# A change to a kernel

A Trainium2 kernel in raw Bass. Each change is traced through the code before it is run; then its result is given, and at the end why.

## The inputs

From the reference program:

~~~python
kernel_name = 'mk_adj_preln_d1_adj_1024_567e30'
_drawn_inputs = setup_inputs
def setup_inputs(seed: int = 0):
    np.random.seed(seed)
    _w = jnp.asarray
    def _rec_inputs():
        import jax
        import jax.numpy as jnp
        _gk = jax.random.key(seed)
        x = -0.0003929 + 0.9999 * jax.random.normal(jax.random.fold_in(_gk, 1), (32, 512, 1024), jnp.float32)
        _a = jax.random.bernoulli(jax.random.fold_in(_gk, 2), 0.0625, (512, 512))
        _a = jnp.logical_or(_a, jnp.swapaxes(_a, -1, -2))
        _a = jnp.logical_or(_a, jnp.eye(512, dtype=bool))
        _af = _a.astype(jnp.float32)
        _af = _af * jax.random.uniform(jax.random.fold_in(_gk, 3), (512, 512), jnp.float32, 0.05, 0.198159)
        adj = _af
        return x, adj
    x, adj = _rec_inputs()
    def _L0_gnn_setup():
        import jax, jax.numpy as jnp
        import numpy as np
        NEG_SLOPE = 0.01
        key = jax.random.key(seed)
        k1, k2, k3, k4, k5 = jax.random.split(key, 5)
        B, C, N, O = (32, 512, 1024, 512)
        x = jax.random.normal(k1, (B, C, N), dtype=jnp.float32)
        wq = jax.random.normal(k2, (C,), dtype=jnp.float32) * (1.0 / np.sqrt(C))
        wk = jax.random.normal(k3, (C,), dtype=jnp.float32) * (1.0 / np.sqrt(C))
        wm = jax.random.normal(k4, (O, C), dtype=jnp.float32) * (1.0 / np.sqrt(C))
        bm = jax.random.normal(k5, (O,), dtype=jnp.float32) * 0.01
        return {'x': x, 'wq': wq, 'wk': wk, 'wm': wm, 'bm': bm}
    _L0_gnn_all = _L0_gnn_setup()
    _L0_gnn_in = {k: v for k, v in _L0_gnn_all.items() if k in ('wq', 'wk', 'bm', )}
    del _L0_gnn_all
    return {
        "x": x,
        "adj": adj,
        "L0_gnn_wq": _L0_gnn_in["wq"],
        "L0_gnn_wk": _L0_gnn_in["wk"],
        "L0_gnn_bm": _L0_gnn_in["bm"],
    }
def setup_inputs(seed=0):
    import zlib
    import numpy as np
    out = dict(_drawn_inputs(seed))
    spreads = {}
    factors = {'L0_gnn_wq': 8.0, 'L0_gnn_wk': 8.0, 'L0_gnn_bm': 8.0}
    for name, (base, spread) in spreads.items():
        noise = np.random.default_rng([zlib.crc32(name.encode()), seed]).standard_normal(out[name].shape)
        drawn = base * np.exp(spread * noise) if base else spread * noise
        out[name] = jnp.asarray(drawn.astype(out[name].dtype))
    for name, factor in factors.items():
        out[name] = (out[name] * factor).astype(out[name].dtype)
    return out
~~~

## The kernel

This version passes the check below. Lines that stand in the diff are not repeated here, as marked.

~~~python
import concourse.bass as bass
from concourse import mybir
from contextlib import ExitStack
def preln_graph_attention_kernel(
    nc: bass.Bass,
    x: bass.AP,
    adj: bass.AP,
    wq: bass.AP,
    wk: bass.AP,
    bm: bass.AP,
    out: bass.AP,
):
    f32, f16, bf16, u32 = mybir.dt.float32, mybir.dt.float16, mybir.dt.bfloat16, mybir.dt.uint32
    ALU = mybir.AluOpType
    ACT = mybir.ActivationFunctionType
    AX = mybir.AxisListType
    NB, C, N = x.shape
    O = adj.shape[0]
    P = 128
    CT, OT, NT = C // P, O // P, N // P
    MH = 512
    HALVES = N // MH
    GROUPS = HALVES * OT
    XS = 3
    OB = 4
    WC = O + 2
    WB = WC // 2
    EPS = 1e-5
    SLOPE = 0.01
    ATT_SCALE = 2.0 ** 15
    Z_CAP = 80.0
    MIN_SCALE = 2.0 ** -120
    EXPONENT_BITS = 0x7F800000
    q_dram = nc.dram_tensor("q_row", [N], f32).ap()
    ab_dram = nc.dram_tensor("ab_rows", [2, N], f32).ap()
    ctx = ExitStack()
    with ctx:
        def sb(name, shape, dt):
            return ctx.enter_context(nc.sbuf_tensor(name, shape, dt))
        def sem(name):
            return ctx.enter_context(nc.semaphore(name))
# ... lines 42 to 59 stand in the diff
        rs1 = sb("rs1", [P, CT], f32)
# ... lines 61 to 67 stand in the diff
        e_col = sb("e_col", [P, 2, NT], f32)
        den = sb("den", [P, NT], f32)
        rden = sb("rden", [P, NT], f32)
        ab_col = sb("ab_col", [P, 2, NT], f32)
# ... lines 72 to 78 stand in the diff
        at = 2 * OT * C + 2 * C
        ident = prep[:, at:at + P]
        qk_w = prep[:, at + P:at + P + 2 * CT].rearrange("p (j c) -> p j c", j=2)
        qk_ws = prep[:, at + P + 8:at + P + 8 + 2 * CT].rearrange("p (j c) -> p j c", j=2)
        amax = prep[:, at + P + 16:at + P + 22]
# ... lines 84 to 94 stand in the diff
        s_wT = sem("adj_transposed")
        s_whi = sem("w_hi_ready")
        s_w_ready = sem("w_ready")
        s_stats = sem("stats_ready")
        s_mv = sem("mean_var_ready")
        s_rs = sem("rstd_step")
        s_rstd = sem("rstd_ready")
        s_xn = sem("xn_ready")
        s_hhi = sem("h_hi_ready")
        s_h = sem("h_ready")
        s_ydone = sem("y_done")
        s_yhi = sem("y_hi_ready")
        s_y = sem("y_ready")
        s_qk = sem("qk_ready")
        s_qout = sem("q_in_dram")
        s_qbc = sem("q_spread")
        s_qmax = sem("qmax_step")
        s_z = sem("z_step")
        s_e = sem("e_ready")
        s_den = sem("den_ready")
        s_rden = sem("rden_ready")
        s_ab = sem("ab_ready")
        s_about = sem("ab_in_dram")
        s_abbc = sem("ab_spread")
        s_a = sem("att_a_ready")
        s_af = sem("att_f_ready")
# ... lines 121 to 166 stand in the diff
                    sp.dma_start(ab_dram.rearrange("j (p t) -> p j t", t=NT), ab_col[:, :, :]).then_inc(s_about, 16)
                    sp.wait_ge(s_about, (s + 2) * 16)
# ... lines 169 to 181 stand in the diff
        @block.gpsimd
# ... lines 183 to 313 stand in the diff
            step.then_inc(s_prep, 1)
            dve.wait_ge(s_prep, 1)
            nc.vector.tensor_scalar(amax_g, amax, MIN_SCALE, None, ALU.max).then_inc(s_prep, 1)
            dve.wait_ge(s_prep, 2)
            nc.vector.tensor_scalar(pow2.bitcast(u32), amax_g.bitcast(u32), EXPONENT_BITS, None,
                                    ALU.bitwise_and).then_inc(s_prep, 1)
            dve.wait_ge(s_prep, 3)
            nc.vector.reciprocal(inv2, pow2).then_inc(s_prep, 1)
            nc.vector.tensor_scalar(out_scale[:, :], pow2[:, 0:OT], 1.0 / ATT_SCALE, None, ALU.mult)
            nc.vector.tensor_copy(qk_scale[:, :], pow2[:, OT:OT + 2])
            dve.wait_ge(s_prep, 4)
            for o in range(OT):
                nc.vector.tensor_scalar(adj_s[:, o, :], adj_f[:, o, :], inv2[:, o:o + 1], None, ALU.mult)
            for j in range(2):
                step = nc.vector.tensor_scalar(qk_ws[:, j, :], qk_w[:, j, :], inv2[:, OT + j:OT + j + 1], None,
# ... lines 329 to 446 stand in the diff
            pe.wait_ge(s_ident, 2)
            pe.wait_ge(s_prep, 5)
            for c in range(CT):
# ... lines 450 to 487 stand in the diff
def kernel(**inputs):
    import numpy as _np
    import concourse.bacc as _bacc
    from concourse import mybir as _mybir
    from concourse.bass_utils import run_bass_kernel_spmd as _run
    nc = _bacc.Bacc("TRN2", target_bir_lowering=False, num_devices=1)
    arrays, args = {}, []
    for name in _INS:
        a = _np.ascontiguousarray(inputs[name])
        arrays[f"in_{name}_dram"] = a
        args.append(nc.dram_tensor(f"in_{name}_dram", a.shape, _mybir.dt.from_np(a.dtype), kind="ExternalInput").ap())
    shape = _np.shape(inputs['x'])
    args.append(nc.dram_tensor("out_0_dram", shape, _mybir.dt.float32, kind="ExternalOutput").ap())
    preln_graph_attention_kernel(nc, *args)
    r = _run(nc, [arrays], core_ids=[0])
    return r.results[0]["out_0_dram"]
~~~

## The check

Each version is built for the chip and then run in the instruction-level simulator with its race detector on. The run must end, and the outputs must be finite and agree with the reference within bounds. A version can fail by a data race, a semaphore race, a deadlock, NaN or inf, wrong values, a read of memory that it has not written, or a refusal by the build. The simulator fills memory that was never written with NaN and refuses most reads of bytes that still belong to an earlier tile. The race detector takes semaphore waits and drains, with what follows from them, as order. Queue order serves between TensorE's matmuls and transposes, except in the row-tile case below; on another engine it does not order a compute instruction's write after an earlier compute instruction's read, whatever the distance. It also counts as data races, when nothing orders them, two engines on one PSUM bank and 32-partition quadrant, reads included; two matmuls from different row tiles of one tiling mode into one bank and quadrant; and two Pool instructions in which different Q7 cores both read or both write the same 16 partitions, the cores being counted from each operand's start partition. A wait on an engine's compute instruction covers its earlier compute instructions. Most reads of SBUF or PSUM bytes last written under another tensor's name are refused, padding included.

## Change 1, to the kernel above

~~~diff
--- before.py
+++ after.py
@@ -42,18 +42,18 @@
         x_sb = sb("x_sb", [P, XS, CT, N], f32)
         h_sb = sb("h_sb", [P, 2, CT, N], f16)
         y_sb = sb("y_sb", [P, 2, 2, NT, WC], f16)
-        att_sb = sb("att_sb", [P, 2, HALVES, 2, NT, MH], f16)
+        att_sb = sb("att_sb", [P, 2, 2, NT, N], f16)
         w_sb = sb("w_sb", [P, 2, CT, WC], f16)
         rows = sb("rows", [P, 2, N], f32)
         xn = sb("xn", [P, 2, N], f32)
-        att_a = sb("att_a", [P, 2, MH], f32)
-        att_f = sb("att_f", [P, 2, MH], f32)
-        relu_out = sb("relu_out", [P, 2, MH], f32)
+        att_a = sb("att_a", [P, 2, N], f32)
+        att_f = sb("att_f", [P, 2, N], f32)
         unused = sb("unused", [P, 2, N], bf16)
         stats = sb("stats", [P, CT, 2, 6], f32)
         mean_var = sb("mean_var", [P, CT, 2], f32)
         var_eps = sb("var_eps", [P, CT], f32)
         minus_half = sb("minus_half", [P, CT], f32)
+        minus_one = sb("minus_one", [P, CT], f32)
         three_halves = sb("three_halves", [P, CT], f32)
         eps = sb("eps", [P, CT], f32)
         rs0 = sb("rs0", [P, CT], f32)
@@ -61,7 +61,8 @@
         rs2 = sb("rs2", [P, CT], f32)
         rs3 = sb("rs3", [P, CT], f32)
         rstd = sb("rstd", [P, CT], f32)
-        qk_col = sb("qk_col", [P, 2, NT], f32)
+        shift = sb("shift", [P, CT], f32)
+        qk_col = sb("qk_col", [P, 2, 2, NT], f32)
         qmax = sb("qmax", [P, 3], f32)
         z_col = sb("z_col", [P, 2, NT], f32)
         r_col = sb("r_col", [P, NT], f32)
@@ -72,7 +73,7 @@
         bias = sb("bias", [P, OT], f32)
         out_scale = sb("out_scale", [P, OT], f32)
         qk_scale = sb("qk_scale", [P, 2], f32)
-        prep = att_sb[:, :, :, :, :, :].rearrange("p a b c d e -> p (a b c d e)").bitcast(f32)
+        prep = att_sb[:, 0, :, :, :].rearrange("p a t m -> p (a t m)").bitcast(f32)
         adj_f = prep[:, 0:OT * C].rearrange("p (o c) -> p o c", o=OT)
         adj_s = prep[:, OT * C:2 * OT * C].rearrange("p (o c) -> p o c", o=OT)
         qk_all = prep[:, 2 * OT * C:2 * OT * C + 2 * C].rearrange("p (j c) -> p j c", j=2)
@@ -84,11 +85,13 @@
         amax_g = prep[:, at + P + 24:at + P + 30]
         pow2 = prep[:, at + P + 32:at + P + 38]
         inv2 = prep[:, at + P + 40:at + P + 46]
+        h_one = att_sb[:, 1, :, 0:CT, :]
         psY = ctx.enter_context(nc.psum_tensor("psY", [P, 2, 2, 512], f32))
         psO = ctx.enter_context(nc.psum_tensor("psO", [P, OB, MH], f32))
         x_loaded = [[sem(f"x_loaded{o}_{p}") for p in range(2)] for o in range(CT)]
         x_stored = [sem(f"x_stored{o}") for o in range(OT)]
-        s_w = sem("weights_loaded")
+        s_adj = [sem(f"adj_loaded{o}") for o in range(OT)]
+        s_w = sem("vectors_loaded")
         s_prep = sem("prep_step")
         s_ident = sem("ident_ready")
         s_const = sem("const_ready")
@@ -121,46 +124,58 @@
         s_ahi = sem("att_hi_ready")
         s_att = sem("att_ready")
         s_odone = sem("out_done")
-        s_relu = sem("out_bank_free")
-        s_added = sem("relu_out_free")
+        s_relu = sem("relu_ready")
+        s_added = sem("residual_added")
         block = ctx.enter_context(nc.Block())
         def slots(eng, slot):
-            slot(-1, 1)
-            with eng.Fori(0, (NB - 2) // 2) as i:
+            for s in (-1, 0, 1):
+                slot(s, s % 2)
+            with eng.Fori(0, (NB - 4) // 2) as i:
                 for par in range(2):
-                    slot(eng.snap(2 * i + par), par)
-            slot(NB - 2, 0)
-            slot(NB - 1, 1)
-        def last(s):
+                    slot(eng.snap(2 * i + (2 + par)), par)
+            for s in (NB - 2, NB - 1):
+                slot(s, s % 2)
+        def ahead(s):
             return NB - 1 - s if isinstance(s, int) else 2
-        def x_tile(eng, b, o, lo=0, hi=N):
+        def is_slot(s, *which):
+            return isinstance(s, int) and s in which
+        def tiles_before(b):
+            return 0 if is_slot(b, 0, 1) else NT // 2
+        def x_tile(b, o, lo=0, hi=N):
             if isinstance(b, int):
                 return x_sb[:, b % XS, o, lo:hi]
             return x_sb[:, bass.ds(b, 1), o, lo:hi]
         def x_slot(eng, b):
             return b if isinstance(b, int) else eng.snap(b % XS)
+        def h_of(b):
+            return h_one if is_slot(b, 1) else h_sb
+        def flat(b, ap):
+            return ap if isinstance(b, int) else ap.rearrange("p (a n) -> p a n", a=1)
         @block.sync
         def _(sp):
-            sp.dma_start(adj_f, adj.rearrange("(t p) c -> p t c", p=P)).then_inc(s_w, 16)
-            for j, w in enumerate((wq, wk)):
-                sp.dma_start(qk_all[:, j, :], w.rearrange("(a c) -> a c", a=1).broadcast_to([P, C])).then_inc(s_w, 16)
-            def load_x(b, par, need_store):
+            for o in range(OT):
+                sp.dma_start(adj_f[:, o, :], adj[o * P:(o + 1) * P, :]).then_inc(s_adj[o], 16)
+            def load_x(b, par, stored):
+                xs = x_slot(sp, b)
                 for o in range(CT):
-                    if need_store is not None:
-                        sp.wait_ge(x_stored[o], need_store)
+                    if not is_slot(b, 0, 1, 2):
+                        sp.wait_ge(x_stored[o], stored)
                     src = x[b, o * P:(o + 1) * P, :] if isinstance(b, int) else \
                         x[bass.ds(b, 1), o * P:(o + 1) * P, :].rearrange("b p n -> p b n")
-                    sp.dma_start(x_tile(sp, x_slot(sp, b), o), src).then_inc(x_loaded[o][par], 16)
-            load_x(0, 0, None)
-            load_x(1, 1, None)
+                    sp.dma_start(x_tile(xs, o), src).then_inc(x_loaded[o][par], 16)
+            load_x(0, 0, 0)
+            load_x(1, 1, 0)
             def slot(s, par):
-                if last(s) >= 2 and not (isinstance(s, int) and s < 0):
+                xs = None if is_slot(s, -1) else x_slot(sp, s)
+                if ahead(s) >= 2 and not is_slot(s, -1):
                     load_x(s + 2, par, s * 16)
-                if last(s) >= 1:
+                if ahead(s) >= 1:
                     sp.wait_ge(s_qk, s + 2)
-                    sp.dma_start(q_dram.rearrange("(p t) -> p t", t=NT), qk_col[:, 0, :]).then_inc(s_qout, 16)
+                    sp.dma_start(q_dram.rearrange("(p t) -> p t", t=NT), qk_col[:, 1 - par, 0, :]).then_inc(s_qout, 16)
+                    if not is_slot(s, -1):
+                        sp.wait_ge(s_att, (s + 1) * NT)
+                        sp.nop(nofuse=True)
                     sp.wait_ge(s_qout, (s + 2) * 16)
-                    sp.wait_ge(s_att, (s + 1) * 2 * NT)
                     sp.dma_start(rows[:, 0, :], q_dram.rearrange("(a n) -> a n", a=1).broadcast_to([P, N]))\
                       .then_inc(s_qbc, 16)
                     sp.wait_ge(s_ab, s + 2)
@@ -169,13 +184,12 @@
                     sp.dma_start(rows[:, :, :],
                                  ab_dram.rearrange("(a j) n -> a j n", a=1).broadcast_to([P, 2, N]))\
                       .then_inc(s_abbc, 16)
-                if not (isinstance(s, int) and s < 0):
-                    xs = x_slot(sp, s)
+                if not is_slot(s, -1):
                     for o in range(OT):
-                        sp.wait_ge(s_added, s * GROUPS + (2 + GROUPS - OT + o + 1))
+                        sp.wait_ge(s_added, s * GROUPS + (CT + GROUPS - OT + o + 1))
                         dst = out[s, o * P:(o + 1) * P, :] if isinstance(s, int) else \
                             out[bass.ds(s, 1), o * P:(o + 1) * P, :].rearrange("b p n -> p b n")
-                        sp.dma_start(dst, x_tile(sp, xs, o)).then_inc(x_stored[o], 16)
+                        sp.dma_start(dst, x_tile(xs, o)).then_inc(x_stored[o], 16)
             slots(sp, slot)
             for o in range(OT):
                 sp.wait_ge(x_stored[o], 16 * NB)
@@ -183,131 +197,177 @@
         def _(pool):
             nc.gpsimd.memset(ident, 0.0).then_inc(s_ident, 1)
             nc.gpsimd.memset(minus_half[:, :], -0.5)
+            nc.gpsimd.memset(minus_one[:, :], -1.0)
             nc.gpsimd.memset(three_halves[:, :], 1.5)
             nc.gpsimd.memset(eps[:, :], EPS).then_inc(s_const, 1)
-            nc.gpsimd.memset(relu_out[:, 0, :], 0.0).then_inc(s_added, 1)
-            nc.gpsimd.memset(relu_out[:, 1, :], 0.0).then_inc(s_added, 1)
             pool.wait_ge(s_ident, 1)
             nc.gpsimd.affine_select(out=ident, in_=ident, compare_op=ALU.not_equal, fill=1.0, base=0,
                                     pattern=[[-1, P]], channel_multiplier=1).then_inc(s_ident, 1)
             pool.wait_ge(s_const, 1)
             def inverse_root(b):
+                STEPS = 8
                 pool.wait_ge(s_mv, b + 1)
                 nc.gpsimd.tensor_tensor(var_eps[:, :], mean_var[:, :, 1], eps[:, :], ALU.add).then_inc(s_rs, 1)
-                pool.wait_ge(s_rs, b * 6 + 1)
+                pool.wait_ge(s_rs, b * STEPS + 1)
                 nc.gpsimd.tensor_tensor(rs0[:, :], var_eps[:, :], minus_half[:, :], ALU.pow).then_inc(s_rs, 1)
-                pool.wait_ge(s_rs, b * 6 + 2)
+                pool.wait_ge(s_rs, b * STEPS + 2)
                 nc.gpsimd.tensor_tensor(rs1[:, :], var_eps[:, :], rs0[:, :], ALU.mult).then_inc(s_rs, 1)
-                pool.wait_ge(s_rs, b * 6 + 3)
+                pool.wait_ge(s_rs, b * STEPS + 3)
                 nc.gpsimd.tensor_tensor(rs2[:, :], rs1[:, :], rs0[:, :], ALU.mult).then_inc(s_rs, 1)
-                pool.wait_ge(s_rs, b * 6 + 4)
+                pool.wait_ge(s_rs, b * STEPS + 4)
                 nc.gpsimd.tensor_tensor(rs3[:, :], rs2[:, :], minus_half[:, :], ALU.mult).then_inc(s_rs, 1)
-                pool.wait_ge(s_rs, b * 6 + 5)
+                pool.wait_ge(s_rs, b * STEPS + 5)
                 nc.gpsimd.tensor_tensor(rs1[:, :], rs3[:, :], three_halves[:, :], ALU.add).then_inc(s_rs, 1)
-                pool.wait_ge(s_rs, b * 6 + 6)
-                nc.gpsimd.tensor_tensor(rstd[:, :], rs1[:, :], rs0[:, :], ALU.mult).then_inc(s_rstd, 1)
+                pool.wait_ge(s_rs, b * STEPS + 6)
+                nc.gpsimd.tensor_tensor(rstd[:, :], rs1[:, :], rs0[:, :], ALU.mult).then_inc(s_rs, 1)
+                pool.wait_ge(s_rs, b * STEPS + 7)
+                nc.gpsimd.tensor_tensor(rs3[:, :], mean_var[:, :, 0], rstd[:, :], ALU.mult).then_inc(s_rs, 1)
+                pool.wait_ge(s_rs, b * STEPS + 8)
+                nc.gpsimd.tensor_tensor(shift[:, :], rs3[:, :], minus_one[:, :], ALU.mult).then_inc(s_rstd, 1)
             inverse_root(0)
             def slot(s, par):
-                if last(s) >= 2:
+                if ahead(s) >= 2:
                     inverse_root(s + 2)
-                if isinstance(s, int) and s < 0:
-                    return
-                xs = x_slot(pool, s)
-                for g in range(GROUPS):
-                    half, o = divmod(g, OT)
-                    pool.wait_ge(s_relu, s * GROUPS + (CT + g + 1))
-                    xt = x_tile(pool, xs, o, half * MH, (half + 1) * MH)
-                    nc.gpsimd.tensor_tensor(xt, xt, relu_out[:, g % 2, :], ALU.add).then_inc(s_added, 1)
             slots(pool, slot)
         @block.scalar
         def _(act):
-            act.dma_start(bias[:, :], bm.rearrange("(t p) -> p t", p=P), allow_slow_non_contiguous=True).then_inc(s_w, 16)
+            for j, w in enumerate((wq, wk)):
+                act.dma_start(qk_all[:, j, :], w.rearrange("(a c) -> a c", a=1).broadcast_to([P, C])).then_inc(s_w, 16)
             for j, w in enumerate((wq, wk)):
                 act.dma_start(qk_w[:, j, :], w.rearrange("(t p) -> p t", p=P), allow_slow_non_contiguous=True)\
                    .then_inc(s_w, 16)
+            act.dma_start(bias[:, :], bm.rearrange("(t p) -> p t", p=P), allow_slow_non_contiguous=True)\
+               .then_inc(s_w, 16)
             for c in range(CT):
-                act.wait_ge(s_wT, c + 1)
+                act.wait_ge(s_wT, CT)
                 nc.scalar.activation(w_sb[:, 0, c, 0:O], psO[:, c, :], ACT.Copy).then_inc(s_whi, 1)
-            def h_hi(b, o):
-                act.wait_ge(s_xn, b * CT + (o + 1))
-                nc.scalar.activation(h_sb[:, 0, o, :], xn[:, o % 2, :], ACT.Relu).then_inc(s_hhi, 1)
-            def exps(b):
+            def h_hi(b, o, xs):
+                if o == 0:
+                    act.wait_ge(s_rstd, b + 1)
+                if not is_slot(b, 0, 1):
+                    act.wait_ge(s_h, b * CT + (o - 1))
+                    nc.scalar.activation(flat(b, xn[:, o % 2, :]), x_tile(xs, o), ACT.Identity,
+                                         bias=shift[:, o:o + 1], scale=rstd[:, o:o + 1]).then_inc(s_xn, 1)
+                nc.scalar.activation(flat(b, h_of(b)[:, 0, o, :]), x_tile(xs, o), ACT.Relu,
+                                     bias=shift[:, o:o + 1], scale=rstd[:, o:o + 1]).then_inc(s_hhi, 1)
+            def exps(b, par):
+                q = qk_col[:, par, 0, :]
                 act.wait_ge(s_z, b * 2 + 2)
+                nc.scalar.activation(rows[:, 1, :], rows[:, 0, :], ACT.Exp, bias=qmax[:, 2:3], scale=SLOPE)
                 nc.scalar.activation(r_col[:, :], z_col[:, 1, :], ACT.Exp)
-                nc.scalar.activation(e_col[:, 0, :], qk_col[:, 0, :], ACT.Exp, bias=qmax[:, 1:2])
-                nc.scalar.activation(e_col[:, 1, :], qk_col[:, 0, :], ACT.Exp, bias=qmax[:, 2:3], scale=SLOPE)
-                nc.scalar.activation(rows[:, 1, :], rows[:, 0, :], ACT.Exp, bias=qmax[:, 2:3], scale=SLOPE)
                 nc.scalar.activation(rows[:, 0, :], rows[:, 0, :], ACT.Exp, bias=qmax[:, 1:2]).then_inc(s_e, 1)
-            def a_part(b, half, t):
-                i = half * NT + t
-                if isinstance(b, int) and b == 0 and i < 2:
-                    pass
-                else:
-                    act.wait_ge(s_af, b * 2 * NT + (i - 1))
+                nc.scalar.activation(e_col[:, 0, :], q, ACT.Exp, bias=qmax[:, 1:2])
+                nc.scalar.activation(e_col[:, 1, :], q, ACT.Exp, bias=qmax[:, 2:3], scale=SLOPE).then_inc(s_e, 1)
+            def att_a_part(b, par, t):
                 if t == 0:
+                    act.wait_ge(s_e, b * 2 + 2)
                     act.wait_ge(s_abbc, b * 16 + 16)
-                nc.scalar.activation(att_a[:, i % 2, :], rows[:, 0, half * MH:(half + 1) * MH], ACT.Copy,
+                if not (is_slot(b, 0) and t < 2):
+                    act.wait_ge(s_af, b * NT + (t - 1))
+                nc.scalar.activation(att_a[:, t % 2, :], rows[:, 0, :], ACT.Copy,
                                      scale=e_col[:, 0, t:t + 1]).then_inc(s_a, 1)
-            def att_hi(b, par, half, t):
-                i = half * NT + t
-                act.wait_ge(s_af, b * 2 * NT + (i + 1))
-                nc.scalar.activation(att_sb[:, par, half, 0, t, :], att_f[:, i % 2, :], ACT.Copy)\
-                  .then_inc(s_ahi, 1)
+            def att_hi(b, par, t):
+                act.wait_ge(s_af, b * NT + (t + 1))
+                nc.scalar.activation(att_sb[:, par, 0, t, :], att_f[:, t % 2, :], ACT.Copy).then_inc(s_ahi, 1)
+            def att_steps(b, par, lo, hi):
+                for t in range(lo, hi, 2):
+                    for step in (att_a_part, att_hi):
+                        for u in (t, t + 1):
+                            step(b, par, u)
+                            yield
             def y_hi(b, par, t):
                 act.wait_ge(s_ydone, b * NT + (t + 1))
                 nc.scalar.activation(y_sb[:, par, 0, t, :].rearrange("p (j c) -> p j c", j=2),
                                      psY[:, t % 2, :, 0:WB], ACT.Copy).then_inc(s_yhi, 1)
             def relu(s, g):
                 act.wait_ge(s_odone, s * GROUPS + (g + 1))
-                act.wait_ge(s_added, s * GROUPS + (g + 1))
-                nc.scalar.activation(relu_out[:, g % 2, :], psO[:, g % OB, :], ACT.Relu,
+                nc.scalar.activation(psO[:, g % OB, :], psO[:, g % OB, :], ACT.Relu,
                                      bias=bias[:, g % OT:g % OT + 1],
                                      scale=out_scale[:, g % OT:g % OT + 1]).then_inc(s_relu, 1)
             for o in range(CT):
-                h_hi(0, o)
+                h_hi(0, o, 0)
             def slot(s, par):
-                first = isinstance(s, int) and s < 0
-                for t in range(0, NT, 2):
-                    if not first:
-                        a_part(s, 1, t)
-                        a_part(s, 1, t + 1)
-                        att_hi(s, par, 1, t)
-                    if last(s) >= 1:
-                        y_hi(s + 1, 1 - par, t)
-                    if not first:
-                        att_hi(s, par, 1, t + 1)
-                    if last(s) >= 1:
-                        y_hi(s + 1, 1 - par, t + 1)
-                if last(s) >= 1:
-                    exps(s + 1)
-                if not first:
-                    for g in range(3):
+                if is_slot(s, -1):
+                    for t in range(NT):
+                        y_hi(0, 0, t)
+                        if t >= 4:
+                            h_hi(1, t - 4, 1)
+                    return
+                steps = att_steps(s, par, tiles_before(s), NT)
+                for t in range(NT if ahead(s) >= 1 else 0):
+                    if is_slot(s, 0) and t == 2:
+                        exps(0, 0)
+                    if not is_slot(s, 0):
+                        next(steps, None)
+                        if tiles_before(s) == 0:
+                            next(steps, None)
+                    y_hi(s + 1, 1 - par, t)
+                for _ in steps:
+                    pass
+                xs = x_slot(act, s + 2) if ahead(s) >= 2 else None
+                relu(s, 0)
+                if is_slot(s, 0):
+                    for g in (1, 2, 3):
                         relu(s, g)
-                if last(s) >= 2:
                     for o in range(CT):
-                        h_hi(s + 2, o)
-                if not first:
-                    for g in range(3, 5):
-                        relu(s, g)
-                if last(s) >= 1:
-                    for t in range(0, NT, 2):
-                        a_part(s + 1, 0, t)
-                        a_part(s + 1, 0, t + 1)
-                        att_hi(s + 1, 1 - par, 0, t)
-                        att_hi(s + 1, 1 - par, 0, t + 1)
-                        if t == 4 and not first:
-                            relu(s, 5)
-                elif not first:
+                        h_hi(2, o, xs)
+                    relu(s, 4)
+                    exps(1, 1)
+                else:
+                    if ahead(s) >= 1:
+                        exps(s + 1, 1 - par)
+                    relu(s, 1)
+                    if ahead(s) >= 2:
+                        h_hi(s + 2, 0, xs)
+                        h_hi(s + 2, 1, xs)
+                    relu(s, 2)
+                    if ahead(s) >= 2:
+                        h_hi(s + 2, 2, xs)
+                        h_hi(s + 2, 3, xs)
+                    relu(s, 3)
+                    relu(s, 4)
+                if ahead(s) >= 1:
+                    steps = att_steps(s + 1, 1 - par, 0, tiles_before(s + 1))
+                    for _ in range(4):
+                        next(steps, None)
                     relu(s, 5)
-                if not first:
-                    relu(s, 6)
-                    relu(s, 7)
+                    for _ in steps:
+                        pass
+                else:
+                    relu(s, 5)
+                relu(s, 6)
+                relu(s, 7)
             slots(act, slot)
         @block.vector
         def _(dve):
-            dve.wait_ge(s_w, 16 * 6)
+            def layer_stats(b, par, o, xs):
+                dve.wait_ge(x_loaded[o][par], b * 8 + (16 - 8 * par))
+                for j in range(2):
+                    step = nc.vector.bn_stats(stats[:, o, j, :], x_tile(xs, o, j * 512, (j + 1) * 512))
+                if o < CT - 1:
+                    return
+                step.then_inc(s_stats, 1)
+                dve.wait_ge(s_stats, b + 1)
+                dve.nop(nofuse=True)
+                for o in range(CT):
+                    step = nc.vector.bn_aggr(mean_var[:, o, :], stats[:, o, :, :].rearrange("p a b -> p (a b)"))
+                step.then_inc(s_mv, 1)
+            def layer_norm(b, o):
+                if o == 0:
+                    dve.wait_ge(s_rstd, b + 1)
+                if not (b == 0 and o < 2):
+                    dve.wait_ge(s_h, b * CT + (o - 1))
+                nc.vector.tensor_scalar(xn[:, o % 2, :], x_tile(b, o), mean_var[:, o, 0:1], rstd[:, o:o + 1],
+                                        ALU.subtract, ALU.mult).then_inc(s_xn, 1)
+            def h_lo(b, o):
+                dve.wait_ge(s_xn, b * CT + (o + 1))
+                dve.wait_ge(s_hhi, b * CT + (o + 1))
+                nc.vector.scalar_tensor_tensor(h_of(b)[:, 1, o, :], xn[:, o % 2, :], 0.0,
+                                               h_of(b)[:, 0, o, :], ALU.max, ALU.subtract).then_inc(s_h, 1)
             for o in range(OT):
+                dve.wait_ge(s_adj[o], 16)
                 nc.vector.reduce_max(amax[:, o:o + 1], adj_f[:, o, :], AX.X, apply_absolute_value=True)
+            dve.wait_ge(s_w, 16 * 5)
             for j in range(2):
                 step = nc.vector.reduce_max(amax[:, OT + j:OT + j + 1], qk_all[:, j, :], AX.X,
                                             apply_absolute_value=True)
@@ -329,118 +389,156 @@
                                                ALU.mult)
             step.then_inc(s_prep, 1)
             dve.wait_ge(s_prep, 5)
-            nc.vector.tensor_copy(w_sb[:, 0, :, O:WC].rearrange("p c j -> p j c"), qk_ws).then_inc(s_prep, 1)
+            w_vec = [w_sb[:, i, :, O:WC].rearrange("p c j -> p j c") for i in range(2)]
+            nc.vector.tensor_copy(w_vec[0], qk_ws).then_inc(s_prep, 1)
+            layer_stats(0, 0, 0, 0)
             dve.wait_ge(s_prep, 6)
-            nc.vector.tensor_tensor(w_sb[:, 1, :, O:WC].rearrange("p c j -> p j c"), qk_ws,
-                                    w_sb[:, 0, :, O:WC].rearrange("p c j -> p j c"), ALU.subtract)
+            nc.vector.tensor_tensor(w_vec[1], qk_ws, w_vec[0], ALU.subtract)
+            for o in range(1, CT):
+                layer_stats(0, 0, o, 0)
             for c in range(CT):
                 dve.wait_ge(s_whi, c + 1)
                 nc.vector.tensor_tensor(w_sb[:, 1, c, 0:O], psO[:, c, :], w_sb[:, 0, c, 0:O], ALU.subtract)\
-                  .then_inc(s_relu, 1)
-            def layer_stats(b, par):
-                xs = x_slot(dve, b)
-                for o in range(CT):
-                    dve.wait_ge(x_loaded[o][par], b * 8 + (16 - 8 * par))
-                    for j in range(2):
-                        step = nc.vector.bn_stats(stats[:, o, j, :],
-                                                  x_tile(dve, xs, o, j * 512, (j + 1) * 512))
-                step.then_inc(s_stats, 1)
-                dve.wait_ge(s_stats, b + 1)
-                dve.nop(nofuse=True)
-                for o in range(CT):
-                    step = nc.vector.bn_aggr(mean_var[:, o, :], stats[:, o, :, :].rearrange("p a b -> p (a b)"))
-                step.then_inc(s_mv, 1)
-            def layer_norm(b):
-                xs = x_slot(dve, b)
-                dve.wait_ge(s_rstd, b + 1)
-                for pair in range(0, CT, 2):
-                    for o in (pair, pair + 1):
-                        if not (isinstance(b, int) and b == 0 and o < 2):
-                            dve.wait_ge(s_h, b * CT + (o - 1))
-                        nc.vector.tensor_scalar(xn[:, o % 2, :] if isinstance(b, int) else xn[:, o % 2:o % 2 + 1, :],
-                                                x_tile(dve, xs, o), mean_var[:, o, 0:1], rstd[:, o:o + 1],
-                                                ALU.subtract, ALU.mult).then_inc(s_xn, 1)
-                    for o in (pair, pair + 1):
-                        dve.wait_ge(s_hhi, b * CT + (o + 1))
-                        nc.vector.scalar_tensor_tensor(h_sb[:, 1, o, :], xn[:, o % 2, :], 0.0,
-                                                       h_sb[:, 0, o, :], ALU.max, ALU.subtract)\
-                          .then_inc(s_h, 1)
-            def att_sum(b, half, t):
-                i = half * NT + t
-                if t == 0:
-                    dve.wait_ge(s_abbc, b * 16 + 16)
-                dve.wait_ge(s_a, b * 2 * NT + (i + 1))
-                if not (isinstance(b, int) and b == 0 and i < 2):
-                    dve.wait_ge(s_att, b * 2 * NT + (i - 1))
-                nc.vector.scalar_tensor_tensor(att_f[:, i % 2, :], rows[:, 1, half * MH:(half + 1) * MH],
-                                               e_col[:, 1, t:t + 1], att_a[:, i % 2, :], ALU.mult, ALU.max)\
-                  .then_inc(s_af, 1)
-            def att_lo(b, par, half, t):
-                i = half * NT + t
-                dve.wait_ge(s_ahi, b * 2 * NT + (i + 1))
-                nc.vector.tensor_tensor(att_sb[:, par, half, 1, t, :], att_f[:, i % 2, :],
-                                        att_sb[:, par, half, 0, t, :], ALU.subtract).then_inc(s_att, 1)
+                  .then_inc(s_added, 1)
+            for o in (0, 2):
+                for step in (layer_norm, h_lo):
+                    step(0, o)
+                    step(0, o + 1)
             def y_lo(b, par, t):
                 dve.wait_ge(s_yhi, b * NT + (t + 1))
-                step = nc.vector.tensor_tensor(qk_col[:, :, t], psY[:, t % 2, 1, WB - 2:WB], qk_scale[:, :], ALU.mult)
+                step = nc.vector.tensor_tensor(qk_col[:, par, :, t], psY[:, t % 2, 1, WB - 2:WB], qk_scale[:, :],
+                                               ALU.mult)
                 if t == NT - 1:
                     step.then_inc(s_qk, 1)
                 nc.vector.tensor_tensor(y_sb[:, par, 1, t, :].rearrange("p (j c) -> p j c", j=2),
                                         psY[:, t % 2, :, 0:WB],
                                         y_sb[:, par, 0, t, :].rearrange("p (j c) -> p j c", j=2),
                                         ALU.subtract).then_inc(s_y, 1)
-            def q_max(b):
+            def q_max(b, par):
                 dve.wait_ge(s_qbc, b * 16 + 16)
                 nc.vector.reduce_max(qmax[:, 0:1], rows[:, 0, :], AX.X).then_inc(s_qmax, 1)
                 dve.wait_ge(s_qmax, b + 1)
-                nc.vector.tensor_scalar(z_col[:, 0, :], qk_col[:, 1, :], qmax[:, 0:1], 1.0 - SLOPE,
+                nc.vector.tensor_scalar(z_col[:, 0, :], qk_col[:, par, 1, :], qmax[:, 0:1], 1.0 - SLOPE,
                                         ALU.add, ALU.mult).then_inc(s_z, 1)
                 nc.vector.tensor_scalar(qmax[:, 1:2], qmax[:, 0:1], -1.0, None, ALU.mult)
                 nc.vector.tensor_scalar(qmax[:, 2:3], qmax[:, 0:1], -SLOPE, None, ALU.mult)
                 dve.wait_ge(s_z, b * 2 + 1)
                 nc.vector.tensor_scalar(z_col[:, 1, :], z_col[:, 0, :], Z_CAP, None, ALU.min).then_inc(s_z, 1)
-            def denominators(b):
-                dve.wait_ge(s_e, b + 1)
-                for t in range(NT):
-                    if not (isinstance(b, int) and b == 0 and t < 2):
-                        dve.wait_ge(s_den, b * NT + (t - 1))
-                    nc.vector.scalar_tensor_tensor(unused[:, t % 2, :], rows[:, 0, :], r_col[:, t:t + 1],
-                                                   rows[:, 1, :], ALU.mult, ALU.max,
-                                                   accum_out=den[:, t:t + 1]).then_inc(s_den, 1)
+            def denominator(b, t):
+                if t == 0:
+                    dve.wait_ge(s_e, b * 2 + 1)
+                if not (is_slot(b, 0) and t < 2):
+                    dve.wait_ge(s_den, b * NT + (t - 1))
+                nc.vector.scalar_tensor_tensor(unused[:, t % 2, :], rows[:, 0, :], r_col[:, t:t + 1],
+                                               rows[:, 1, :], ALU.mult, ALU.max,
+                                               accum_out=den[:, t:t + 1]).then_inc(s_den, 1)
+            def a_and_b(b):
                 dve.wait_ge(s_den, b * NT + NT)
                 nc.vector.reciprocal(rden[:, :], den[:, :]).then_inc(s_rden, 1)
                 dve.wait_ge(s_rden, b + 1)
                 nc.vector.tensor_scalar(ab_col[:, 1, :], rden[:, :], ATT_SCALE, None, ALU.mult)
                 nc.vector.scalar_tensor_tensor(ab_col[:, 0, :], rden[:, :], ATT_SCALE, r_col[:, :],
                                                ALU.mult, ALU.mult).then_inc(s_ab, 1)
-            layer_stats(0, 0)
-            layer_norm(0)
+            def att_sum(b, par, t):
+                if t == 0:
+                    dve.wait_ge(s_e, b * 2 + 2)
+                dve.wait_ge(s_a, b * NT + (t + 1))
+                if not (is_slot(b, 0) and t < 2):
+                    dve.wait_ge(s_att, b * NT + (t - 1))
+                nc.vector.scalar_tensor_tensor(att_f[:, t % 2, :], rows[:, 1, :], e_col[:, 1, t:t + 1],
+                                               att_a[:, t % 2, :], ALU.mult, ALU.max).then_inc(s_af, 1)
+            def att_lo(b, par, t):
+                dve.wait_ge(s_ahi, b * NT + (t + 1))
+                nc.vector.tensor_tensor(att_sb[:, par, 1, t, :], att_f[:, t % 2, :],
+                                        att_sb[:, par, 0, t, :], ALU.subtract).then_inc(s_att, 1)
+            def att_steps(b, par, lo, hi):
+                for t in range(lo, hi, 2):
+                    for step in (att_sum, att_lo):
+                        for u in (t, t + 1):
+                            step(b, par, u)
+                            yield
+            def add(s, g, xs):
+                half, o = divmod(g, OT)
+                dve.wait_ge(s_relu, s * GROUPS + (g + 1))
+                xt = x_tile(xs, o, half * MH, (half + 1) * MH)
+                nc.vector.tensor_tensor(xt, flat(s, psO[:, g % OB, :]), xt, ALU.add).then_inc(s_added, 1)
             def slot(s, par):
-                first = isinstance(s, int) and s < 0
-                for t in range(0, NT, 2):
-                    if not first:
-                        att_sum(s, 1, t)
-                        att_sum(s, 1, t + 1)
-                        att_lo(s, par, 1, t)
-                    if last(s) >= 1:
-                        y_lo(s + 1, 1 - par, t)
-                    if not first:
-                        att_lo(s, par, 1, t + 1)
-                    if last(s) >= 1:
-                        y_lo(s + 1, 1 - par, t + 1)
-                if last(s) >= 2:
-                    layer_stats(s + 2, par)
-                if last(s) >= 1:
-                    q_max(s + 1)
-                    denominators(s + 1)
-                if last(s) >= 2:
-                    layer_norm(s + 2)
-                if last(s) >= 1:
-                    for t in range(0, NT, 2):
-                        att_sum(s + 1, 0, t)
-                        att_sum(s + 1, 0, t + 1)
-                        att_lo(s + 1, 1 - par, 0, t)
-                        att_lo(s + 1, 1 - par, 0, t + 1)
+                if is_slot(s, -1):
+                    for t in range(NT):
+                        y_lo(0, 0, t)
+                        if t < CT:
+                            layer_stats(1, 1, t, 1)
+                        elif t < CT + 2:
+                            o = (t - CT) * 2
+                            for step in (layer_norm, h_lo):
+                                step(1, o)
+                                step(1, o + 1)
+                    return
+                steps = att_steps(s, par, tiles_before(s), NT)
+                for t in range(NT if ahead(s) >= 1 else 0):
+                    if is_slot(s, 0):
+                        if t == 1:
+                            q_max(0, 0)
+                        if 3 <= t < 7:
+                            denominator(0, 2 * (t - 3))
+                            denominator(0, 2 * (t - 3) + 1)
+                        if t == 7:
+                            a_and_b(0)
+                    else:
+                        next(steps, None)
+                        if tiles_before(s) == 0:
+                            next(steps, None)
+                    y_lo(s + 1, 1 - par, t)
+                for _ in steps:
+                    pass
+                xs = x_slot(dve, s)
+                if ahead(s) >= 2:
+                    xs2 = x_slot(dve, s + 2)
+                    for o in range(CT):
+                        layer_stats(s + 2, par, o, xs2)
+                if is_slot(s, 0):
+                    for g in range(4):
+                        add(s, g, xs)
+                    for o in range(CT):
+                        h_lo(2, o)
+                    q_max(1, 1)
+                    add(s, 4, xs)
+                    for t in range(NT):
+                        denominator(1, t)
+                    a_and_b(1)
+                    for g in range(5, GROUPS):
+                        add(s, g, xs)
+                    return
+                if ahead(s) >= 1:
+                    q_max(s + 1, 1 - par)
+                add(s, 0, xs)
+                if ahead(s) >= 1:
+                    for t in range(NT // 2):
+                        denominator(s + 1, t)
+                add(s, 1, xs)
+                if ahead(s) >= 1:
+                    for t in range(NT // 2, NT):
+                        denominator(s + 1, t)
+                    a_and_b(s + 1)
+                add(s, 2, xs)
+                if ahead(s) >= 2:
+                    h_lo(s + 2, 0)
+                    h_lo(s + 2, 1)
+                add(s, 3, xs)
+                if ahead(s) >= 2:
+                    h_lo(s + 2, 2)
+                    h_lo(s + 2, 3)
+                if ahead(s) >= 1:
+                    steps = att_steps(s + 1, 1 - par, 0, tiles_before(s + 1))
+                    for g in (4, 5):
+                        for _ in range(4):
+                            next(steps, None)
+                        add(s, g, xs)
+                else:
+                    add(s, 4, xs)
+                    add(s, 5, xs)
+                add(s, 6, xs)
+                add(s, 7, xs)
             slots(dve, slot)
         @block.tensor
         def _(pe):
@@ -450,38 +548,45 @@
                 for o in range(OT):
                     step = nc.tensor.transpose(psO[:, c, o * P:(o + 1) * P], adj_s[:, o, c * P:(c + 1) * P], ident)
                 step.then_inc(s_wT, 1)
-            pe.wait_ge(s_relu, CT)
-            def y_gemm(b):
+            pe.wait_ge(s_added, CT)
+            def y_gemm(b, par):
                 for t in range(NT):
-                    if not (isinstance(b, int) and b == 0 and t < 2):
+                    if not (is_slot(b, 0) and t < 2):
                         pe.wait_ge(s_y, b * NT + (t - 1))
                     for c in range(CT):
                         if t == 0:
                             pe.wait_ge(s_h, b * CT + (c + 1))
                         for n, (hp, wp) in enumerate(((0, 0), (0, 1), (1, 0))):
                             for j in range(2):
-                                step = nc.tensor.matmul(psY[:, t % 2, j, 0:WB], h_sb[:, hp, c, t:N:NT],
+                                step = nc.tensor.matmul(psY[:, t % 2, j, 0:WB], h_of(b)[:, hp, c, t:N:NT],
                                                         w_sb[:, wp, c, j * WB:(j + 1) * WB],
                                                         start=(c == 0 and n == 0), stop=(c == CT - 1 and n == 2))
                     step.then_inc(s_ydone, 1)
+            def out_part(s, par, g, t):
+                half, o = divmod(g, OT)
+                if t == 0:
+                    pe.wait_ge(s_added, s * GROUPS + (g + 1))
+                if g == 0:
+                    pe.wait_ge(s_y, s * NT + (t + 1))
+                    pe.wait_ge(s_att, s * NT + (t + 1))
+                for n, (yp, ap) in enumerate(((0, 0), (0, 1), (1, 0))):
+                    step = nc.tensor.matmul(psO[:, g % OB, :], y_sb[:, par, yp, t, o * P:(o + 1) * P],
+                                            att_sb[:, par, ap, t, half * MH:(half + 1) * MH],
+                                            start=(t == 0 and n == 0), stop=(t == NT - 1 and n == 2))
+                if t == NT - 1:
+                    step.then_inc(s_odone, 1)
             def out_gemm(s, par):
-                for g in range(GROUPS):
-                    half, o = divmod(g, OT)
-                    pe.wait_ge(s_relu, s * GROUPS + (g + 1))
+                if tiles_before(s) == 0:
                     for t in range(NT):
-                        if g == 0:
-                            pe.wait_ge(s_y, s * NT + (t + 1))
-                        if o == 0:
-                            pe.wait_ge(s_att, s * 2 * NT + (half * NT + t + 1))
-                        for n, (yp, ap) in enumerate(((0, 0), (0, 1), (1, 0))):
-                            step = nc.tensor.matmul(psO[:, g % OB, :], y_sb[:, par, yp, t, o * P:(o + 1) * P],
-                                                    att_sb[:, par, half, ap, t, :],
-                                                    start=(t == 0 and n == 0), stop=(t == NT - 1 and n == 2))
-                    step.then_inc(s_odone, 1)
+                        for g in range(OT):
+                            out_part(s, par, g, t)
+                for g in range(OT if tiles_before(s) == 0 else 0, GROUPS):
+                    for t in range(NT):
+                        out_part(s, par, g, t)
             def slot(s, par):
-                if last(s) >= 1:
-                    y_gemm(s + 1)
-                if not (isinstance(s, int) and s < 0):
+                if ahead(s) >= 1:
+                    y_gemm(s + 1, 1 - par)
+                if not is_slot(s, -1):
                     out_gemm(s, par)
             slots(pe, slot)
 _INS = ['x', 'adj', 'L0_gnn_wq', 'L0_gnn_wk', 'L0_gnn_bm']
~~~

### Trace

1. Hunks in order.
   - Buffers: `att_sb` becomes `[P,2,2,NT,N]`. `att_a` and `att_f` double, `relu_out` goes, `minus_one` and `shift` arrive, and `qk_col` gains a parity dimension.
   - Aliases: `prep` uses only `att_sb[:,0]`, and `h_one` is `att_sb[:,1,:,0:CT,:]`.
   - Semaphores: `s_adj[o]` is new, `s_w` covers five vector loads, `s_relu` counts ACT relus, and `s_added` counts DVE weight parts and then DVE adds.
   - Slots: -1, 0, 1, then 14 trips of two (2..29), then 30 and 31.
   - SP: `s_att` waits are in units of 8.
   - Pool: only `inverse_root`, now 8 steps plus `shift`.
   - ACT: computes `h_hi` from x, writes `xn` for b>=2, and does relu in place in `psO`.
   - DVE: residual add from PSUM, interleaved steps.
   - PE: `out_part`, with t outermost over four banks for s=0,1.

2. Space in bytes.
   - Large tensors: x 49152, h 16384, y 32896, att 65536, w 8224, rows, xn, att_a and att_f 32768 together, unused 4096. The sum is 209056.
   - Small tensors: stats 192, mean_var 32, eleven of 16 bytes = 176, qk_col 128, qmax 12, z 64, r 32, e 64, den and rden 64, ab 64, bias and out_scale 32, qk_scale 8. The sum is 868.
   - The total is 209924 against the about 208 KiB that the Trainium skill's SBUF page gives as usable. The about 2,900 bytes left exceed 32-byte padding on about 25 small tensors.
   - `prep` holds 8192 f32 and its last use ends at 5120+128+46=5294. `psY` and `psO` fill eight banks.

3. Setup. `dve.wait_ge(s_w, 16 * 5)` equals two `qk_all`, two `qk_w` and one `bias` load. Each adj row block has its own semaphore. The PE's `pe.wait_ge(s_added, CT)` follows both weight halves, because each DVE part waits for `s_whi`. ACT reads `bias` only after DVE signals that follow the `s_w` wait.

4. Is `s_added` counted rightly without the pool memsets? Group G=8s+g reuses the bank of G-4, whose add brings the count to 4+(G-4)+1=G+1, exactly the PE's wait. For G<4 the weight parts supply it. The store waits for 8s+9+o, the count after group 4+o. `s_relu` starts at 0 and add waits for 8s+g+1.

5. PSUM conflicts. Bank g goes PE, `s_odone`, ACT in place, `s_relu`, DVE, `s_added`, PE. Both engines work in fp32 there, and `add` has one PSUM input. In slots 0 and 1 the four open accumulation groups sit in four different banks, so one group's start cannot clear another's bits. For `psY`, tile T waits for `s_y` >= T-1, which says T-2 was read by ACT and DVE.

6. `inverse_root`. Increments 1..7 end with `rstd` and 8 is `rs3`; the next batch starts at b*8+1. The rewrite of `rs3` follows `s_rs` 7, past its reader at 6. Can batch b overwrite `rstd` or `shift` under readers of b-1? `s_mv` b+1 comes from DVE after `y_lo(b-1,...)`, hence after ACT's `y_hi`, which sits behind `h_hi(b-1)`. For b=1 the aggregate comes at t=3 of slot -1, after `y_lo(0,3)`. For b=2 it comes after `y_lo(1,7)`. `mean_var` is rewritten only after DVE has gone through `s_rstd` and `s_xn`, or `s_hhi`.

7. Slot -1 as a possible deadlock. DVE at t=4 needs `s_hhi` 6, from ACT after `y_hi(0,5)`, which needs `s_ydone` 6. PE t=5 needs `s_y` 4, already given by `y_lo(0,3)`. DVE at t=5 needs `s_hhi` 8, after `y_hi(0,7)`; PE t=7 needs `s_y` 6, given by `y_lo(0,5)` just before. The chain moves with no margin to spare.

8. `xn` changes writer. DVE makes 8 increments for b=0,1. ACT's ninth waits for `s_h` 7, that is `h_lo(1,2)`, which DVE issues after `layer_norm(1,3)`, so writers do not mix. For b>=2, `s_h` >= 4b+o-1 frees exactly the buffer of o-2. `h_sb` for b is rewritten after all `y_hi(b-1)`, so PE has finished reading.

9. `h_one` against attention. h(1) lives in `att_sb[:,1]` and is read by `y_gemm(1)` in slot 0. Attention for batch 0 writes parity 0, and `tiles_before(1)` is 0, so parity 1 is first overwritten in slot 1, after relus that waited for PE groups behind `y_gemm(1)`. Parity 0 overlays `prep`, whose transposes finished before `s_wT` 4 and whose DVE readers precede `s_af`.

10. Slot 0. `q_max(0,0)` comes at t=1, `exps(0,0)` before `y_hi(1,2)`, denominators at t=3..6, `a_and_b(0)` at t=7. SP then delivers a and b, and all eight attention tiles follow. `h_hi(2,2)` needs `s_h` 9 from `h_lo(2,0)`, after adds 0..3 whose relus ACT has already issued. `exps(1,1)` needs `s_z` 4 from `q_max(1,1)`, placed after those `h_lo` calls. SP has loaded q(1) after `s_att` 8.

11. Middle slot s. ACT order: relu 0, exps, relu 1, h 0-1, relu 2, h 2-3, relus 3-4, four attention steps, relu 5. DVE order: q_max, add 0, denominators, add 1, denominators, a_and_b, add 2, h_lo 0-1, add 3, h_lo 2-3, four steps, add 4, four steps, add 5. `h_hi(s+2,2)` needs the `h_lo` after add 2, whose relu is already issued. `s_a` for tile 2 follows relu 5, and PE group 5 needs only add 1. No cycle. The generators give 8 steps for four tiles and 16 in slot 1, on both engines alike.

12. Rows and small columns. The q load into `rows` waits for `s_att` 8(s+1), covering both engines' reads. The a/b load follows `s_ab`, which follows `s_e` 2b+1, signalled after both row exponentials. `e_col` carries the second increment, and its readers wait for 2b+2. `qmax` is rewritten after that wait in `att_sum`. `qk_col` parity keeps `q_max(0)` apart from `y_lo(1)`.

13. In `exps`, a read of `rows[:, 0, :]` is followed by its in-place write with no semaphore between. Is this new? The old pair was adjacent; now only the `r_col` instruction stands between. The Trainium skill calls ACT strict FIFO, but that alone is not completion order, so this is residual risk in an unaltered dependency.

14. x buffers. `load_x(2)` has no store wait, its slot being fresh, and `s_qk` 1 puts it after DVE's wait for x(0). b=3 waits for `x_stored` 16. The last reader of the old data, add, comes before the store. Slots 30 and 31 issue no load; slot 31 only drains tiles 4..7 and eight groups. Dynamic operands get a matching `[P,1,n]` view through `flat`.

15. No step leads to a failure. The riskiest new access is attention for batch 1 over `h_one`, closed by `pe` issuing `y_gemm(s + 1, 1 - par)` before the groups whose `s_odone` ACT awaits. The remaining doubt is step 13 and the tight space. A pass is the forecast.

Verdict before the run: it passes the check (chance of passing: 82 in 100).

### Result

The version passed the check.

## Why change 1 passed

A near version failed with a data race:

~~~text
RaceCondition: Single-core race (core 0)
READ(e_col) without proper synchronization with prior op WRITE(e_col) which is Activation instruction #71, but this READ is only synchronized with Activation instructions through #70.
Prior Instruction I-709 : ACT Activation out=[dt.float32@e_col_set:[[16, 128], [1, 8]]] in=[dt.float32@qk_col_set+16:[[32, 128], [1, 8]], dt.float32@qmax_set+1:[[3, 128], [1, 1]], 1, 0] func=ActivationFunctionType.Exp 
[cut]
~~~

From that version to this one:

~~~diff
--- before.py
+++ after.py
@@ -261,4 +261,5 @@
             def att_a_part(b, par, t):
                 if t == 0:
+                    act.wait_ge(s_e, b * 2 + 2)
                     act.wait_ge(s_abbc, b * 16 + 16)
                 if not (is_slot(b, 0) and t < 2):
~~~

The weakest place is the column `e_col[:, 0, :]`, which ACT writes in `exps` and later reads back as `scale=e_col[:, 0, t:t + 1]`. `exps` signals `s_e` twice: after the in-place `rows[:, 0, :]` exponential, and after both `e_col` writes.

DVE's `denominator` waits only for `b * 2 + 1`. For batch 1 the chain through `s_ab`, SP's two transfers and `s_abbc` therefore carries only the first signal. The near version had that chain alone. Its message names the write with input `qk_col_set+16` and bias `qmax_set+1`. That is parity 1 and column 0, so `exps(1, 1)` (instruction #71), with order reaching only #70. The reader is likely `att_a_part(1, 1, 0)`.

In slot 1 that read precedes every `y_hi(2, t)`, and relus 5 to 7 of slot 0 depend on adds 1 to 3, issued before `s_z` 4. By tracing, batch 0 is ordered anyway through `s_yhi`, `s_y` and `s_ydone`, and batches from 2 on through `s_relu`: their `a_and_b` follows `add(s, 1, xs)`, whose relu ACT issues after `exps`.

This version adds `act.wait_ge(s_e, b * 2 + 2)`. The rule comes from the message and the check: ACT's queue order does not make its own write visible. The Trainium skill's VectorE page supports it, reporting a ScalarE accumulator output read stale as the next `scale`. The near version on a chip: not run.

The trace in hindsight. Step 12 decided it: `e_col` "carries the second increment, and its readers wait for 2b+2". It did not say that `s_abbc` alone reaches only the first increment, and step 15 named `h_one` as the riskiest access instead, so the edge that the near version lacked was closed in one clause. Step 2 rested partly on an assumed 32-byte padding; the accepted build settles that the tensors fit. The pass also settles step 13 for the checker: the in-place `rows[:, 0, :]` exponential raised no race. No semaphore orders that pair; why the checker raised no race is not shown, and for the chip it stays open. The tight chain in step 7 ran without deadlock.

To carry over. When one completion signal is split in two so that some readers may start early, check for each reader, those on the producing engine included, which of the two increments its whole wait chain carries.
